# A change to a kernel

A Trainium2 kernel in Tile for eight cores. Each change is traced through the code before it is run; then its result is given, and at the end why.

## The inputs

From the reference program:

~~~python
kernel_name = 'mk_seq_postln_d1_jaxref_r8_e3c83c'
~~~

The reference program's inputs, by name, type and shape, before any split over the cores:

~~~text
L0_attn_hidden_states: bfloat16 [8, 512, 256]
L0_attn_W_qkvz: bfloat16 [256, 12288]
L0_attn_W_ba: bfloat16 [256, 64]
L0_attn_conv_weight: bfloat16 [8192, 4]
L0_attn_A_log: bfloat16 [32]
L0_attn_dt_bias: bfloat16 [32]
L0_attn_norm_weight: bfloat16 [128]
L0_attn_W_out: bfloat16 [4096, 256]
L0_ffn_W_up: bfloat16 [1024, 256]
L0_ffn_W_gate: bfloat16 [1024, 256]
L0_ffn_W_down: bfloat16 [256, 1024]
~~~

## The kernel

This version passes the check below.

~~~python
import concourse.bass as bass
import concourse.tile as tile
from concourse import mybir
BF = mybir.dt.bfloat16
F32 = mybir.dt.float32
ALU = mybir.AluOpType
AF = mybir.ActivationFunctionType
AX = mybir.AxisListType
NK, NV, D, S, C = 16, 32, 128, 512, 4
KHG = 2
NG = NK // KHG
HG = 2 * KHG
def input_shard_spec():
    return {"L0_attn_hidden_states": (("core_a", "core_b", "hbm"), None, None)}
def bc(ap, axis, n):
    a = ap.unsqueeze(axis)
    shp = list(a.shape)
    shp[axis] = n
    return a.to_broadcast(shp)
def kernel(tc, ins, outs):
    nc = tc.nc
    V, A, G, PE, SP = nc.vector, nc.scalar, nc.gpsimd, nc.tensor, nc.sync
    x_d = ins["L0_attn_hidden_states"]
    wq_d = ins["L0_attn_W_qkvz"]
    wba_d = ins["L0_attn_W_ba"]
    cw_d = ins["L0_attn_conv_weight"]
    al_d = ins["L0_attn_A_log"]
    dtb_d = ins["L0_attn_dt_bias"]
    nw_d = ins["L0_attn_norm_weight"]
    wo_d = ins["L0_attn_W_out"]
    wu_d, wg_d, wd_d = ins["L0_ffn_W_up"], ins["L0_ffn_W_gate"], ins["L0_ffn_W_down"]
    out = outs[0]
    from contextlib import ExitStack
    with ExitStack() as es:
        cst = es.enter_context(tc.tile_pool(name="cst", bufs=1))
        wrk = es.enter_context(tc.tile_pool(name="wrk", bufs=2))
        grp = es.enter_context(tc.tile_pool(name="grp", bufs=2))
        dr = es.enter_context(tc.tile_pool(name="dr", bufs=1, space=bass.MemoryType.DRAM))
        pp = es.enter_context(tc.tile_pool(name="pp", bufs=2, space=bass.MemoryType.PSUM))
        def ps(tag, dt=F32, n=512):
            if tag in "AB":
                tag = "F"
            return pp.tile([128, n], dt, tag=tag, name="ps" + tag, bufs={"F": 5, "I": 1, "S": 2}[tag])
        chain = [None]
        def ordered(i):
            if chain[0] is not None:
                tc.add_manual_dep(i.ins, chain[0].ins.name,
                                  mybir.DependencyInfo(mybir.DependencyClass.NoSync, mybir.DependencyReason.DATA),
                                  reason="act table order")
            chain[0] = i
            return i
        identf = cst.tile([128, 128], F32, name="identf")
        ident = cst.tile([128, 128], BF, name="ident")
        G.memset(identf[:], 1.0)
        G.affine_select(identf[:], identf[:], pattern=[[1, 128]], compare_op=ALU.is_equal,
                        fill=0.0, base=0, channel_multiplier=-1)
        V.tensor_copy(ident[:], identf[:])
        i32f = cst.tile([128, 32], F32, name="i32f")
        V.tensor_add(i32f[:], identf[:, 0:32], identf[:, 32:64])
        V.tensor_add(i32f[:], i32f[:], identf[:, 64:96])
        V.tensor_add(i32f[:], i32f[:], identf[:, 96:128])
        i32c = cst.tile([128, 32], BF, name="i32c")
        V.tensor_copy(i32c[:], i32f[:])
        eps6 = cst.tile([128, 1], F32, name="eps6")
        V.memset(eps6[:], 1e-6)
        eps5 = cst.tile([128, 1], F32, name="eps5")
        V.memset(eps5[:], 1e-5)
        onesf = cst.tile([128, 128], F32, name="onesf")
        V.memset(onesf[:], 1.0)
        one1 = cst.tile([128, 1], F32, name="one1")
        V.memset(one1[:], 1.0)
        selq = cst.tile([128, 4, 36], BF, name="selq")
        V.memset(selq[:], 0.0)
        V.memset(selq[:, 0, 32:33], 1.0)
        V.memset(selq[:, 1, 33:34], 1.0)
        V.memset(selq[:, 2, 0:2], 1.0)
        V.memset(selq[:, 3, 2:4], 1.0)
        sel1 = cst.tile([128, 16], BF, name="sel1")
        V.memset(sel1[:], 0.0)
        V.memset(sel1[:, 8:9], 1.0)
        msk = cst.tile([128, 5, 32], BF, name="msk")
        blk = cst.tile([128, 6, 32], F32, name="blk")
        for li in range(6):
            b = 1 << li
            nb = 128 // b
            full = wrk.tile([128, 128], F32, tag="mfull", name="mfull")
            V.memset(full[:], 1.0)
            G.affine_select(full[:], full[:], pattern=[[-b, nb], [0, b]], compare_op=ALU.is_ge,
                            fill=0.0, base=0, channel_multiplier=1)
            G.affine_select(full[:], full[:], pattern=[[b, nb], [0, b]], compare_op=ALU.is_ge,
                            fill=0.0, base=b - 1, channel_multiplier=-1)
            V.tensor_add(blk[:, li, :], full[:, 0:32], full[:, 32:64])
            V.tensor_add(blk[:, li, :], blk[:, li, :], full[:, 64:96])
            V.tensor_add(blk[:, li, :], blk[:, li, :], full[:, 96:128])
        lowf = wrk.tile([128, 128], F32, tag="mfull", name="lowf")
        V.memset(lowf[:], 1.0)
        G.affine_select(lowf[:], lowf[:], pattern=[[-1, 128]], compare_op=ALU.is_ge,
                        fill=0.0, base=-1, channel_multiplier=1)
        low = cst.tile([128, 32], F32, name="low")
        for q in range(4):
            V.tensor_copy(low[32 * q:32 * q + 32, :], lowf[32 * q:32 * q + 32, 32 * q:32 * q + 32])
        for li in range(5):
            m0 = wrk.tile([128, 32], F32, tag="m0", name="m0")
            V.tensor_sub(m0[:], blk[:, li + 1, :], blk[:, li, :])
            V.tensor_mul(m0[:], m0[:], low[:])
            V.tensor_sub(msk[:, li, :], i32f[:], m0[:])
        cmask = cst.tile([128, C, 128], BF, name="cmask")
        V.memset(cmask[:], 0.0)
        G.affine_select(cmask[:], cmask[:], pattern=[[0, C], [1, 128]], compare_op=ALU.is_ge,
                        fill=-1e30, base=0, channel_multiplier=-1)
        Ls, Rs = [], []
        for i in range(2):
            L = cst.tile([128, S], BF, name="L%d" % i)
            R = cst.tile([128, S], BF, name="R%d" % i)
            V.memset(L[:], 1.0)
            V.memset(R[:], 1.0)
            Ls.append(L)
            Rs.append(R)
        xtok = grp.tile([128, C, 256], BF, tag="og", name="xtok", bufs=3)
        SP.dma_start(xtok[:], x_d[0].rearrange("(c p) d -> p c d", p=128))
        wba = cst.tile([128, 2, 64], BF, name="wba")
        SP.dma_start(wba[:], wba_d.rearrange("(k p) n -> p k n", p=128))
        cwn = wrk.tile([64, 512], BF, tag="sq", name="cwn", bufs=4)
        SP.dma_start(cwn[:], cw_d.rearrange("(n p) j -> n (p j)", p=128))
        alog = cst.tile([32, 1], BF, name="alog")
        SP.dma_start(alog[:], al_d.rearrange("(h o) -> h o", o=1))
        dtb = cst.tile([32, 1], BF, name="dtb")
        SP.dma_start(dtb[:], dtb_d.rearrange("(h o) -> h o", o=1))
        nw = cst.tile([128, 1], BF, name="nw")
        SP.dma_start(nw[:], nw_d.rearrange("(h o) -> h o", o=1))
        wq_v = wq_d.rearrange("(k p) (h n) -> p k h n", p=128, h=NK)
        wo_v = wo_d.rearrange("(h p) n -> p h n", p=128)
        yacc = cst.tile([128, C, 256], F32, name="yacc")
        V.tensor_copy(yacc[:], xtok[:])
        xT = cst.tile([128, 2, S], BF, name="xT")
        for k in range(2):
            p = ps("B", BF)
            for c in range(C):
                PE.transpose(p[:, 128 * c:128 * c + 128], xtok[:, c, 128 * k:128 * k + 128], ident[:])
            V.tensor_copy(xT[:, k, :], p[:])
        cw = cst.tile([128, 64, 4], F32, name="cw")
        p = ps("B", BF)
        for j in range(4):
            PE.transpose(p[:, 64 * j:64 * j + 64], cwn[:, j:512:4], ident[0:64, 0:64])
        V.tensor_copy(cw[:].rearrange("p n j -> p j n"), p[:, 0:256].rearrange("p (j n) -> p j n", j=4))
        def project(w):
            p = ps("A")
            for k in range(2):
                PE.matmul(p[:], lhsT=w[:, k, :], rhs=xT[:, k, :], start=(k == 0), stop=(k == 1))
            return p
        npre = [0]
        def pre_tile(p):
            pre = wrk.tile([128, S + 4], BF, tag="pre", name="pre", bufs=3)
            G.memset(pre[:, 0:3], 0.0)
            if npre[0] % 2 == 0:
                A.activation(pre[:, 3:3 + S], p[:], AF.Copy)
            else:
                V.tensor_copy(pre[:, 3:3 + S], p[:])
            npre[0] += 1
            return pre
        def diags(n):
            dg = wrk.tile([128, 4, 128], BF, tag="dg", name="dg", bufs=3)
            G.affine_select(dg[:], bc(cw[:, n, :], 2, 128), pattern=[[0, 4], [1, 128]], compare_op=ALU.is_equal,
                            fill=0.0, base=0, channel_multiplier=-1)
            return dg
        nwf = cst.tile([128, 1], F32, name="nwf")
        V.tensor_copy(nwf[:], nw[:])
        dtbf = cst.tile([32, 1], F32, name="dtbf")
        negA = cst.tile([32, 1], F32, name="negA")
        wbr = cst.tile([128, 2, 2, NK, 2], BF, name="wbr")
        onesr = cst.tile([32, 128], F32, name="onesr")
        GLBh = cst.tile([128, NV, C], F32, name="GLBh")
        GLB = GLBh[:].rearrange("p h c -> p c h")
        sS = cst.tile([128, C, NV], F32, name="sS")
        beta = cst.tile([128, C, NV], F32, name="beta")
        lnbT = cst.tile([128, C, NV], F32, name="lnbT")
        ktS = cst.tile([128, C, NV], F32, name="ktS")
        gdec = cst.tile([128, C, NV], F32, name="gdec")
        gl_d = dr.tile([32, C], F32, name="gl_d")
        hml_d = dr.tile([NV, 2, 3, S], BF, name="hml_d")
        eq_d = dr.tile([NV, S], BF, name="eq_d")
        def gates():
            V.tensor_copy(dtbf[:], dtb[:])
            ordered(A.activation(negA[:], alog[:], AF.Exp))
            V.tensor_scalar(negA[:], negA[:], -1.0, None, ALU.mult)
            for w in range(2):
                V.tensor_copy(wbr[:, :, w, :, :],
                              wba[:].rearrange("p k (h w) -> p k h w", w=4)[:, :, :, 2 * w:2 * w + 2])
            wbf = wbr[:].rearrange("p k w h r -> p k w (h r)")
            pb = ps("I")
            pa = ps("S")
            for k in range(2):
                PE.matmul(pb[0:32, :], lhsT=wbf[:, k, 0, :], rhs=xT[:, k, :], start=(k == 0), stop=(k == 1))
            for k in range(2):
                PE.matmul(pa[0:32, :], lhsT=wbf[:, k, 1, :], rhs=xT[:, k, :], start=(k == 0), stop=(k == 1))
            ez = [grp.tile([128, 2, S], F32, tag="PA", name="e%d" % i, bufs=3) for i in range(2)]
            ta, tb, tcc = ez[0][0:32, 0, :], ez[0][0:32, 1, :], ez[1][0:32, 0, :]
            Q = ez[1][0:64, 1, :]
            rem = ez[0][64:96, 0, :]
            Gc = Q[0:32, :]
            def softplus(dst, src):
                ordered(A.activation(tb, src, AF.Abs))
                ordered(A.activation(tb, tb, AF.Exp, scale=-1.0))
                ordered(A.activation(tb, tb, AF.Ln, bias=one1[0:32, :]))
                V.scalar_tensor_tensor(dst, src, 0.0, tb, ALU.max, ALU.add)
            V.tensor_scalar(ta, pa[0:32, :], dtbf[:], None, ALU.add)
            softplus(tcc, ta)
            V.tensor_scalar(tcc, tcc, negA[:], None, ALU.mult)
            V.memset(onesr[:], 1.0)
            for c in range(C):
                V.tensor_tensor_scan(Gc[:, 128 * c:128 * c + 128], onesr[:], tcc[:, 128 * c:128 * c + 128],
                                     0.0, ALU.mult, ALU.add)
            SP.dma_start(gl_d[:], Gc.rearrange("h (c t) -> h c t", c=C)[:, :, 127])
            SP.dma_start(GLBh[:], gl_d[:].unsqueeze(0).to_broadcast([128, NV, C]))
            hml = grp.tile([64, 3, S], BF, tag="og", name="hml", bufs=3)
            rem = wrk.tile([32, S], F32, tag="rl", name="rem", bufs=1)[:]
            V.tensor_copy(hml[0:32, 0, :], Gc)
            V.tensor_sub(rem, Gc, hml[0:32, 0, :])
            V.tensor_copy(hml[0:32, 1, :], rem)
            V.tensor_sub(rem, rem, hml[0:32, 1, :])
            V.tensor_copy(hml[0:32, 2, :], rem)
            V.tensor_scalar(hml[32:64, :, :], hml[0:32, :, :], -1.0, None, ALU.mult)
            for q in range(2):
                SP.dma_start(hml_d[:, q], hml[32 * q:32 * q + 32, :, :])
            eqs = wrk.tile([32, S], BF, tag="sq", name="eqs", bufs=4)
            ordered(A.activation(eqs[:], Gc, AF.Exp))
            SP.dma_start(eq_d[:], eqs[:])
            V.tensor_scalar(ta, pb[0:32, :], -1.0, None, ALU.mult)
            softplus(tcc, ta)
            V.tensor_scalar(Q[32:64, :], tcc, -1.0, None, ALU.mult)
            QT = grp.tile([128, C, 64], F32, tag="og", name="QT", bufs=3)
            p = ps("I")
            for c in range(C):
                PE.transpose(p[:, 64 * c:64 * c + 64], Q[:, 128 * c:128 * c + 128], identf[0:64, 0:64])
            V.tensor_copy(QT[:], p[:, 0:256].rearrange("p (c t) -> p c t", c=C))
            V.tensor_copy(lnbT[:], QT[:, :, 32:64])
            ordered(A.activation(sS[:], QT[:, :, 0:32], AF.Exp))
            V.tensor_scalar(sS[:], sS[:], -1.0, None, ALU.mult)
            ordered(A.activation(beta[:], lnbT[:], AF.Exp))
            V.tensor_sub(ktS[:], GLB, QT[:, :, 0:32])
            ordered(A.activation(ktS[:], ktS[:], AF.Exp))
            ordered(A.activation(gdec[:], GLB, AF.Exp))
        bigbd = cst.tile([128, 5, 16, 128], BF, name="bigbd")
        TTFs = [bigbd[:, 0 + i] for i in range(2)]
        PBDs = [bigbd[:, 2 + i] for i in range(2)]
        TBD = bigbd[:, 4]
        TA = cst.tile([64, 16, 64], BF, name="TA")
        for i in (2, 4, 0, 3, 1):
            G.memset(bigbd[:, i], 0.0)
        G.memset(TA[:], 0.0)
        st = [dict() for _ in range(NG)]
        def stage_qkvz(g):
            d = st[g]
            kq = grp.tile([128, KHG, C, 2, 128], BF, tag="kq", name="kq", bufs=4)
            v = grp.tile([128, C, HG, 128], BF, tag="v", name="v", bufs=3)
            zs = grp.tile([128, HG, S], BF, tag="zs", name="zs", bufs=3)
            d["kq"], d["v"], d["zs"] = kq, v, zs
            wqk = wrk.tile([128, 2, KHG, 768], BF, tag="wqk", name="wqk")
            for k in range(2):
                SP.dma_start(wqk[:, k], wq_v[:, k, KHG * g:KHG * g + KHG, :])
            sqs = []
            units = []
            for w, (off, t0) in enumerate(((128, NK), (0, 0))):
                for kl in range(KHG):
                    units.append(("qk", kl, w, wqk[:, :, kl, off:off + 128], t0 + KHG * g + kl))
            for hl in range(HG):
                kl, r = hl // 2, hl % 2
                units.append(("v", hl, 0, wqk[:, :, kl, 256 + 128 * r:384 + 128 * r],
                              2 * NK + 2 * (KHG * g + kl) + r))
                units.append(("z", hl, 0, wqk[:, :, kl, 512 + 128 * r:640 + 128 * r], None))
            def proj(u):
                p = project(u[3])
                if u[0] == "z":
                    return p, None
                return pre_tile(p), diags(u[4])
            def conv(u, pre, dg):
                kind, a, w = u[0], u[1], u[2]
                if kind == "z":
                    ordered(A.activation(zs[:, a, :], pre[:], AF.Silu))
                    return
                p2 = ps("B")
                if kind == "qk":
                    for j in range(4):
                        PE.matmul(p2[:], lhsT=dg[:, j, :], rhs=pre[:, j:j + S], start=(j == 0), stop=(j == 3))
                    ordered(A.activation(kq[:, a, :, w, :], p2[:].rearrange("p (c t) -> p c t", c=C), AF.Silu))
                    sq = wrk.tile([128, C, 128], BF, tag="sq", name="sq", bufs=4)
                    G.tensor_tensor(sq[:], kq[:, a, :, w, :], kq[:, a, :, w, :], ALU.mult)
                    sqs.append(sq)
                    return
                for c in range(C):
                    for j in range(4):
                        PE.matmul(p2[:, 128 * c:128 * c + 128], lhsT=pre[:, 128 * c + j:128 * c + j + 128],
                                  rhs=dg[:, j, :], start=(j == 0), stop=(j == 3))
                ordered(A.activation(v[:, :, a, :], p2[:].rearrange("p (c d) -> p c d", c=C), AF.Silu))
            prev = None
            for i, u in enumerate(units):
                cur = (u,) + proj(u)
                if prev is not None:
                    conv(*prev)
                prev = cur
                if i == 9:
                    pq = ps("A")
                    for j, sq in enumerate(sqs):
                        PE.matmul(pq[0:36, :], lhsT=selq[:, j, :], rhs=sq[:], start=(j == 0), stop=(j == 3))
                    qk2 = wrk.tile([36, S], F32, tag="qk2", name="qk2")
                    V.tensor_copy(qk2[:], pq[0:36, :])
                    d["qk2"] = qk2
            conv(*prev)
        def stage_norm(g):
            d = st[g]
            qk2 = d["qk2"]
            ordered(A.activation(qk2[32:34, :], qk2[32:34, :], AF.Ln, bias=eps6[32:34, :]))
            rk = wrk.tile([34, S], BF, tag="rk", name="rk", bufs=1)
            ordered(A.activation(rk[32:34, :], qk2[32:34, :], AF.Exp, scale=-0.5))
            rk_d = dr.tile([KHG, S], BF, tag="rk_d", name="rk_d", bufs=2)
            SP.dma_start(rk_d[:], rk[32:34, :])
            RK = wrk.tile([128, KHG, S], BF, tag="RK", name="RK", bufs=1)
            SP.dma_start(RK[:], rk_d[:].unsqueeze(0).to_broadcast([128, KHG, S]))
            for kl in range(KHG):
                kv = d["kq"][:, kl, :, 0, :]
                V.tensor_mul(kv, kv, RK[:, kl, :].rearrange("p (c t) -> p c t", c=C))
            qe = wrk.tile([HG, S], BF, tag="qe", name="qe", bufs=4)
            V.tensor_scalar(qe[:], qk2[0:HG, :], 1.28e-4, 1.28e-10, ALU.mult, ALU.add)
            d["qe"] = qe
        def stage_prep(g):
            d = st[g]
            kq = d["kq"]
            hs = slice(HG * g, HG * g + HG)
            EQ = grp.tile([128, HG, S], BF, tag="EQ", name="EQ")
            d["EQ"] = EQ
            SP.dma_start(EQ[:], eq_d[hs, :].unsqueeze(0).to_broadcast([128, HG, S]))
            for k in range(KHG):
                for r in range(2):
                    eq = EQ[:, 2 * k + r, :].rearrange("p (c t) -> p c t", c=C)
                    V.tensor_mul(eq, eq, kq[:, k, :, 1, :])
            ktok = grp.tile([128, C, KHG, 128], BF, tag="ktok", name="ktok")
            d["ktok"] = ktok
            for k in range(KHG):
                pt = ps("B", BF)
                for c in range(C):
                    PE.transpose(pt[:, 128 * c:128 * c + 128], kq[:, k, c, 0, :], ident[:])
                A.activation(ktok[:, :, k, :], pt[:].rearrange("p (c d) -> p c d", c=C), AF.Copy)
        def stage_rows(g):
            L, R = Ls[g % 2], Rs[g % 2]
            for hl in range(HG):
                b0 = 32 * hl
                SP.dma_start(L[b0 + 3:b0 + 6, :], hml_d[HG * g + hl, 1])
                SP.dma_start(R[b0:b0 + 3, :], hml_d[HG * g + hl, 0])
        def stage_e(g):
            d = st[g]
            kq = d["kq"]
            L, R = Ls[g % 2], Rs[g % 2]
            PM = grp.tile([128, C, HG, 128], BF, tag="PM", name="PM")
            PA = grp.tile([128, C, HG, 128], BF, tag="PA", name="PA", bufs=3)
            d["PM"], d["PA"] = PM, PA
            for k in range(KHG):
                pes = [ps("A") for r in range(2)]
                for r in range(2):
                    PE.matmul(pes[r][:], lhsT=ident[:], rhs=cmask[:].rearrange("p c t -> p (c t)"),
                              start=True, stop=False)
                for c in range(C):
                    for r in range(2):
                        b0 = 32 * (2 * k + r)
                        cs = slice(128 * c, 128 * c + 128)
                        PE.matmul(pes[r][:, cs], lhsT=L[b0:b0 + 6, cs], rhs=R[b0:b0 + 6, cs],
                                  start=False, stop=(c == C - 1), tile_position=(b0, 0))
                Es = []
                for r in range(2):
                    hl = 2 * k + r
                    Eb = wrk.tile([128, 2, C, 128], BF, tag="Eb", name="Eb")
                    ordered(A.activation(Eb[:, 1], pes[r][:].rearrange("p (c t) -> p c t", c=C), AF.Exp))
                    for c in range(C):
                        ordered(A.activation(Eb[:, 0, c, :], pes[r][:, 128 * c:128 * c + 128], AF.Exp,
                                             bias=lnbT[:, c, HG * g + hl:HG * g + hl + 1]))
                    Es.append(Eb)
                for cp in range(2):
                    c2 = slice(2 * cp, 2 * cp + 2)
                    pk = ps("B")
                    pkv = pk[:].rearrange("p (c m t) -> p c m t", c=2, m=2)
                    for ci in range(2):
                        c = 2 * cp + ci
                        PE.matmul(pk[:, 256 * ci:256 * ci + 256], lhsT=kq[:, k, c, 0, :],
                                  rhs=kq[:, k, c, :, :], start=True, stop=True)
                    for r in range(2):
                        hl = 2 * k + r
                        V.tensor_mul(PM[:, c2, hl, :], pkv[:, :, 0, :], Es[r][:, 0, c2, :])
                        V.tensor_mul(PA[:, c2, hl, :], pkv[:, :, 1, :], Es[r][:, 1, c2, :])
            PMu = PM[:].rearrange("p c h t -> p (c h) t")
            PBD = PBDs[g % 2]
            for q in range(4):
                qs = slice(32 * q, 32 * q + 32)
                G.affine_select(PBD[qs, :, qs], PMu[qs, :, qs], pattern=[[0, 16], [1, 32]],
                                compare_op=ALU.not_equal, fill=1.0, base=0, channel_multiplier=-1)
        def stage_inv(g):
            d = st[g]
            PMu = d["PM"][:].rearrange("p c h t -> p (c h) t")
            PBD, TTF = PBDs[g % 2], TTFs[g % 2]
            T = None
            for li in range(5):
                pr = ps("I")
                for u in range(16):
                    PE.matmul(pr[:, 32 * u:32 * u + 32], lhsT=PBD[:, u, :], rhs=(i32c[:] if T is None else T[:, u, :]),
                              start=True, stop=True)
                Rm = wrk.tile([128, 16, 32], BF, tag="Rm", name="Rm")
                V.tensor_mul(Rm[:], pr[:].rearrange("p (u t) -> p u t", u=16), bc(msk[:, li, :], 1, 16))
                if T is None:
                    T = Rm
                else:
                    pt = ps("I")
                    for u in range(16):
                        PE.matmul(pt[:, 32 * u:32 * u + 32], lhsT=TBD[:, u, :], rhs=Rm[:, u, :], start=True, stop=True)
                    T = wrk.tile([128, 16, 32], BF, tag="T", name="T")
                    A.activation(T[:], pt[:].rearrange("p (u t) -> p u t", u=16), AF.Copy)
                TT = wrk.tile([128, 16, 32], BF, tag="TT", name="TT")
                V.transpose(TT[:].rearrange("p u t -> p (u t)"), T[:].rearrange("p u t -> p (u t)"))
                dst = TBD if li < 4 else TTF
                for q in range(4):
                    qs = slice(32 * q, 32 * q + 32)
                    eng = G if q == 0 else V
                    eng.tensor_copy(dst[qs, :, qs], TT[qs, :, :])
                yield
            pa2 = ps("I")
            for u in range(16):
                for q in (0, 2):
                    PE.matmul(pa2[32 * q + 32:32 * q + 64, 32 * u:32 * u + 32],
                              lhsT=PMu[32 * q:32 * q + 32, u, 32 * q + 32:32 * q + 64],
                              rhs=T[32 * q:32 * q + 32, u, :], start=True, stop=True,
                              tile_position=(32 * q, 32 * q + 32))
            yield
            A2 = wrk.tile([128, 16, 32], BF, tag="A2", name="A2", bufs=1)
            for q in (1, 3):
                A.activation(A2[32 * q:32 * q + 32, :, :],
                             pa2[32 * q:32 * q + 32, :].rearrange("p (u t) -> p u t", u=16), AF.Copy, scale=-1.0)
            po = ps("I")
            for u in range(16):
                for q in (0, 2):
                    q1 = slice(32 * q + 32, 32 * q + 64)
                    if q == 0:
                        PE.matmul(po[q1, 32 * u:32 * u + 32], lhsT=TT[q1, u, :], rhs=A2[q1, u, :],
                                  start=True, stop=True, tile_position=(32 * q + 32, 32 * q + 32))
                    PE.matmul(po[32 * q:32 * q + 32, 32 * u:32 * u + 32], lhsT=A2[q1, u, :], rhs=TT[q1, u, :],
                              start=True, stop=True, tile_position=(32 * q + 32, 32 * q))
            pov = po[:].rearrange("p (u t) -> p u t", u=16)
            for q in (0, 2):
                A.activation(TTF[32 * q:32 * q + 32, :, 32 * q + 32:32 * q + 64], pov[32 * q:32 * q + 32], AF.Copy)
            G.tensor_copy(TA[0:32, :, 0:32], T[0:32, :, :])
            G.tensor_copy(TA[32:64, :, 32:64], T[32:64, :, :])
            A.activation(TA[32:64, :, 0:32], pov[32:64], AF.Copy)
            yield
            A3 = wrk.tile([128, 16, 64], BF, tag="A3", name="A3", bufs=1)
            for hh in range(2):
                p3 = ps("I")
                for u in range(8):
                    PE.matmul(p3[64:128, 64 * u:64 * u + 64], lhsT=PMu[0:64, 8 * hh + u, 64:128],
                              rhs=TA[0:64, 8 * hh + u, :], start=True, stop=True, tile_position=(0, 64))
                A.activation(A3[64:128, 8 * hh:8 * hh + 8, :],
                             p3[64:128, :].rearrange("p (u t) -> p u t", u=8), AF.Copy, scale=-1.0)
            for hh in range(2):
                p4 = ps("I")
                for u in range(8):
                    PE.matmul(p4[0:64, 64 * u:64 * u + 64], lhsT=A3[64:128, 8 * hh + u, :],
                              rhs=TTF[64:128, 8 * hh + u, 64:128], start=True, stop=True, tile_position=(64, 0))
                A.activation(TTF[0:64, 8 * hh:8 * hh + 8, 64:128],
                             p4[0:64, :].rearrange("p (u t) -> p u t", u=8), AF.Copy)
        def stage_scan(g):
            d = st[g]
            kq, k0 = d["kq"], 0
            v, zs, EQ, ktok, PA, TTF = d["v"], d["zs"], d["EQ"], d["ktok"], d["PA"], TTFs[g % 2]
            og = grp.tile([128, HG, S], BF, tag="og", name="og", bufs=3)
            d["og"] = og
            hs = slice(HG * g, HG * g + HG)
            Sst = None
            h4 = lambda p_: p_[:].rearrange("p (h d) -> p h d", h=HG)
            for c in range(C):
                if c < C - 1:
                    kt = wrk.tile([128, KHG, 2, 128], BF, tag="kt", name="kt")
                    G.tensor_tensor(kt[:], bc(ktok[:, c, :, :], 2, 2),
                                    bc(ktS[:, c, hs].rearrange("p (k r) -> p k r", r=2), 3, 128), ALU.mult)
                    if Sst is not None:
                        Sd = wrk.tile([128, HG, 128], BF, tag="Sd", name="Sd")
                        G.tensor_tensor(Sd[:], Sst[:], bc(gdec[:, c, hs], 2, 128), ALU.mult)
                if Sst is not None:
                    U = wrk.tile([128, HG, 128], BF, tag="U", name="U")
                    pk2 = ps("S")
                    for k in range(KHG):
                        PE.matmul(pk2[:, 256 * k:256 * k + 256], lhsT=kq[:, k0 + k, c, 0, :],
                                  rhs=Sst[:, 2 * k:2 * k + 2, :], start=True, stop=True)
                    V.tensor_mul(U[:], h4(pk2), bc(sS[:, c, hs], 2, 128))
                    V.tensor_add(U[:], U[:], v[:, c, :, :])
                    Uu = U[:]
                else:
                    Uu = v[:, c, :, :]
                vn = wrk.tile([128, HG, 128], BF, tag="vn", name="vn")
                pv = ps("S")
                for hl in range(HG):
                    PE.matmul(pv[:, 128 * hl:128 * hl + 128], lhsT=TTF[:, c * HG + hl, :], rhs=Uu[:, hl, :],
                              start=True, stop=True)
                V.tensor_mul(vn[:], h4(pv), bc(beta[:, c, hs], 2, 128))
                if c < C - 1:
                    Sn = wrk.tile([128, HG, 128], BF, tag="Sn", name="Sn")
                    p5 = ps("S")
                    for hl in range(HG):
                        PE.matmul(p5[:, 128 * hl:128 * hl + 128], lhsT=kt[:, hl // 2, hl % 2, :], rhs=vn[:, hl, :],
                                  start=True, stop=True)
                    if Sst is None:
                        A.activation(Sn[:], h4(p5), AF.Copy)
                    else:
                        V.tensor_add(Sn[:], h4(p5), Sd[:])
                p6 = ps("S")
                for hl in range(HG):
                    o6 = p6[:, 128 * hl:128 * hl + 128]
                    if Sst is not None:
                        PE.matmul(o6, lhsT=Sst[:, hl, :], rhs=EQ[:, hl, 128 * c:128 * c + 128], start=True, stop=False)
                    PE.matmul(o6, lhsT=vn[:, hl, :], rhs=PA[:, c, hl, :], start=(Sst is None), stop=True)
                V.tensor_mul(og[:, :, 128 * c:128 * c + 128], h4(p6), zs[:, :, 128 * c:128 * c + 128])
                if c < C - 1:
                    Sst = Sn
                yield
        def stage_out(g):
            og = st[g]["og"]
            hs = slice(HG * g, HG * g + HG)
            wo = wrk.tile([128, HG, 256], BF, tag="wo", name="wo", bufs=1)
            SP.dma_start(wo[:], wo_v[:, hs, :])
            V.tensor_scalar(wo[:], wo[:], nwf[:], None, ALU.mult)
            pss = ps("A")
            for hl in range(HG):
                sq = wrk.tile([128, S], BF, tag="sq", name="sq", bufs=4)
                A.activation(sq[:], og[:, hl, :], AF.Square)
                PE.matmul(pss[0:HG, :], lhsT=sel1[:, 8 - hl:8 - hl + HG], rhs=sq[:], start=(hl == 0), stop=(hl == HG - 1))
            rl = wrk.tile([HG, S], F32, tag="rl", name="rl", bufs=1)
            V.scalar_tensor_tensor(rl[:], pss[0:HG, :], 1.0 / 128.0, st[g]["qe"][:], ALU.mult, ALU.add)
            ordered(A.activation(rl[:], rl[:], AF.Ln))
            rb_ = wrk.tile([HG, S], BF, tag="rb_", name="rb_", bufs=1)
            ordered(A.activation(rb_[:], rl[:], AF.Exp, scale=-0.5))
            r_d = dr.tile([HG, S], BF, tag="r_d", name="r_d", bufs=2)
            SP.dma_start(r_d[:], rb_[:])
            RB = grp.tile([128, HG, S], BF, tag="RB", name="RB", bufs=1)
            SP.dma_start(RB[:], r_d[:].unsqueeze(0).to_broadcast([128, HG, S]))
            V.tensor_mul(og[:], og[:], RB[:])
            for t2 in range(2):
                py = ps("B")
                for t in range(2):
                    tk = 2 * t2 + t
                    for hl in range(HG):
                        PE.matmul(py[:, 256 * t:256 * t + 256], lhsT=og[:, hl, 128 * tk:128 * tk + 128],
                                  rhs=wo[:, hl, :], start=(hl == 0), stop=(hl == HG - 1))
                V.tensor_add(yacc[:, 2 * t2:2 * t2 + 2, :], yacc[:, 2 * t2:2 * t2 + 2, :],
                             py[:].rearrange("p (t d) -> p t d", t=2))
        def exp_set():
            ordered(A.preload_act_table_set("natural_log_exp_and_others"))
        def weave(*gens):
            gens = list(gens)
            while gens:
                for x in list(gens):
                    try:
                        next(x)
                    except StopIteration:
                        gens.remove(x)
        wugT = cst.tile([128, 2, 2, 1024], BF, name="wugT")
        wuT, wgT = wugT[:, 0], wugT[:, 1]
        wdT = cst.tile([128, 8, 256], BF, name="wdT")
        fsc = cst.tile([128, 3], F32, name="fsc")
        sgd = cst.tile([128, 1], F32, name="sgd")
        def ffn_prep():
            wun = grp.tile([128, 8, 256], BF, tag="og", name="wun", bufs=3)
            SP.dma_start(wun[:], wu_d.rearrange("(e p) d -> p e d", p=128))
            wgn = grp.tile([128, 8, 256], BF, tag="og", name="wgn", bufs=3)
            SP.dma_start(wgn[:], wg_d.rearrange("(e p) d -> p e d", p=128))
            wdn = grp.tile([128, 2, 1024], BF, tag="og", name="wdn", bufs=3)
            SP.dma_start(wdn[:], wd_d.rearrange("(k p) e -> p k e", p=128))
            asum = cst.tile([128, 3], F32, name="asum")
            for i, t in enumerate((wun, wgn, wdn)):
                V.tensor_reduce(asum[:, i:i + 1], t[:].rearrange("p a b -> p (a b)"), axis=AX.X, op=ALU.add,
                                apply_absolute_value=True)
            p = ps("A")
            PE.matmul(p[:, 0:3], lhsT=onesf[:], rhs=asum[:], start=True, stop=True)
            V.tensor_scalar(fsc[:], p[:, 0:3], 1.0 / 262144.0, 1e-8, ALU.mult, ALU.add)
            fth = cst.tile([128, 3], F32, name="fth")
            fthn = cst.tile([128, 3], F32, name="fthn")
            V.tensor_scalar(fth[:], fsc[:], 0.5, None, ALU.mult)
            V.tensor_scalar(fthn[:], fsc[:], -0.5, None, ALU.mult)
            V.tensor_mul(sgd[:], fsc[:, 1:2], fsc[:, 2:3])
            for i, t in enumerate((wun, wgn, wdn)):
                fl = t[:].rearrange("p a b -> p (a b)")
                pos = grp.tile([128, 2048], BF, tag="RB", name="pos", bufs=1)
                V.tensor_scalar(pos[:], fl, fth[:, i:i + 1], None, ALU.is_gt)
                V.tensor_scalar(fl, fl, fthn[:, i:i + 1], None, ALU.is_lt)
                V.tensor_sub(fl, pos[:], fl)
            for t, dT in ((wun, wuT), (wgn, wgT)):
                for k in range(2):
                    for eh in range(2):
                        p = ps("B", BF)
                        for e in range(4):
                            PE.transpose(p[:, 128 * e:128 * e + 128], t[:, 4 * eh + e, 128 * k:128 * k + 128], ident[:])
                        A.activation(dT[:, k, 512 * eh:512 * eh + 512], p[:], AF.Copy)
            for e2 in range(4):
                p = ps("B", BF)
                for e in range(2):
                    for k in range(2):
                        PE.transpose(p[:, 256 * e + 128 * k:256 * e + 128 * k + 128],
                                     wdn[:, k, 128 * (2 * e2 + e):128 * (2 * e2 + e) + 128], ident[:])
                A.activation(wdT[:, 2 * e2:2 * e2 + 2, :], p[:].rearrange("p (e d) -> p e d", e=2), AF.Copy)
        exp_set()
        gates()
        stage_rows(0)
        stage_qkvz(0)
        exp_set()
        stage_norm(0)
        stage_e(0)
        stage_qkvz(1)
        for i in range(NG + 2):
            chains = []
            if i < NG:
                chains.append(stage_inv(i))
            if 1 <= i <= NG:
                chains.append(stage_scan(i - 1))
            weave(*chains)
            if i < NG:
                stage_prep(i)
            exp_set()
            if i + 1 < NG:
                stage_rows(i + 1)
                stage_norm(i + 1)
            if i >= 2:
                stage_out(i - 2)
            if i + 1 < NG:
                stage_e(i + 1)
            if i + 2 < NG:
                stage_qkvz(i + 2)
            if i == 0:
                ffn_prep()
        def layernorm(dst, src, nm):
            st = cst.tile([128, C, 6], F32, name=nm + "st")
            mv = cst.tile([128, C, 2], F32, name=nm + "mv")
            rs = cst.tile([128, C, 1], F32, name=nm + "rs")
            for c in range(C):
                V.bn_stats(st[:, c, :], src[:, c, :])
                V.bn_aggr(mv[:, c, :], st[:, c, :])
            ordered(A.activation(rs[:], mv[:, :, 1:2], AF.Ln, bias=eps5[:]))
            ordered(A.activation(rs[:], rs[:], AF.Exp, scale=-0.5))
            for c in range(C):
                V.tensor_scalar(dst[:, c, :], src[:, c, :], mv[:, c, 0:1], rs[:, c, :], ALU.subtract, ALU.mult)
        h1 = grp.tile([128, C, 256], F32, tag="v", name="h1", bufs=3)[:]
        y2 = grp.tile([128, C, 256], F32, tag="v", name="y2", bufs=3)[:]
        hids = [grp.tile([128, 4, S], BF, tag="zs", name="hid%d" % i, bufs=3) for i in range(2)]
        h1b = wrk.tile([128, C, 256], BF, tag="A3", name="h1b", bufs=1)[:]
        hT = wrk.tile([128, 2, S], BF, tag="rl", name="hT", bufs=1)[:]
        fin = grp.tile([128, C, 256], BF, tag="EQ", name="fin")[:]
        tok = ordered(A.preload_act_table_set("natural_log_exp_and_others"))
        layernorm(h1, yacc, "l1")
        V.tensor_copy(h1b, h1)
        for k in range(2):
            p = ps("B", BF)
            for c in range(C):
                PE.transpose(p[:, 128 * c:128 * c + 128], h1b[:, c, 128 * k:128 * k + 128], ident[:])
            V.tensor_copy(hT[:, k, :], p[:])
        for e in range(8):
            pu = ps("A")
            for k in range(2):
                PE.matmul(pu[:], lhsT=wuT[:, k, 128 * e:128 * e + 128], rhs=hT[:, k, :], start=(k == 0), stop=(k == 1))
            pg = ps("B")
            for k in range(2):
                PE.matmul(pg[:], lhsT=wgT[:, k, 128 * e:128 * e + 128], rhs=hT[:, k, :], start=(k == 0), stop=(k == 1))
            su = wrk.tile([128, S], BF, tag="sq", name="su", bufs=4)
            ordered(A.activation(su[:], pu[:], AF.Silu, scale=fsc[:, 0:1]))
            V.tensor_mul(hids[e // 4][:, e % 4, :], pg[:], su[:])
        for t2 in range(2):
            py = ps("S")
            for t in range(2):
                tk = 2 * t2 + t
                for e in range(8):
                    PE.matmul(py[:, 256 * t:256 * t + 256], lhsT=hids[e // 4][:, e % 4, 128 * tk:128 * tk + 128],
                              rhs=wdT[:, e, :], start=(e == 0), stop=(e == 7))
            V.scalar_tensor_tensor(y2[:, 2 * t2:2 * t2 + 2, :].rearrange("p t d -> p (t d)"), py[:], sgd[:],
                                   h1[:, 2 * t2:2 * t2 + 2, :].rearrange("p t d -> p (t d)"), ALU.mult, ALU.add)
        ordered(A.preload_act_table_set("natural_log_exp_and_others"))
        layernorm(fin, y2, "l2")
        every = bigbd[:, 0:4].rearrange("p a u t -> p (a u t)").rearrange("p (r f) -> p r f", r=8)
        with tc.collective(replica_groups=[list(range(8))], shared_outs=[every], sems=1) as cc:
            (recv,) = cc.sems
            cc.remote_dma_broadcast_einops(every, fin.rearrange("p c d -> p (c d)"), remote_sem=recv,
                                           repeat="R p f -> S p R f")
            cc.wait_inc(recv, 16, acquire=[every])
        for r in range(8):
            eng = SP if r % 2 == 0 else A
            eng.dma_start(out[r].rearrange("(c p) d -> p c d", p=128),
                          every[:, r, :].rearrange("p (c d) -> p c d", c=C))
~~~

## The check

Each version is built for the chip and then run in the instruction-level simulator with its race detector on. The run must end, and the outputs must be finite and agree with the reference within bounds. A version can fail by a data race, a semaphore race, a deadlock, NaN or inf, wrong values, a read of memory that it has not written, or a refusal by the build. The simulator fills memory that was never written with NaN and refuses most reads of bytes that still belong to an earlier tile. Tile gives a tile its slot at its first write; tiles of one tag take their slots in the order in which the code first writes them, while other ready work may be reordered; a deadlock over slots is found when the kernel is built.

## Change 1, to the kernel above

~~~diff
--- before.py
+++ after.py
@@ -49,6 +49,20 @@
                                   reason="act table order")
             chain[0] = i
             return i
+        xtok = grp.tile([128, C, 256], BF, tag="og", name="xtok", bufs=3)
+        SP.dma_start(xtok[:], x_d[0].rearrange("(c p) d -> p c d", p=128))
+        wba = cst.tile([128, 2, 64], BF, name="wba")
+        SP.dma_start(wba[:], wba_d.rearrange("(k p) n -> p k n", p=128))
+        cwn = wrk.tile([64, 512], BF, tag="sq", name="cwn", bufs=4)
+        SP.dma_start(cwn[:], cw_d.rearrange("(n p) j -> n (p j)", p=128))
+        alog = cst.tile([32, 1], BF, name="alog")
+        SP.dma_start(alog[:], al_d.rearrange("(h o) -> h o", o=1))
+        dtb = cst.tile([32, 1], BF, name="dtb")
+        SP.dma_start(dtb[:], dtb_d.rearrange("(h o) -> h o", o=1))
+        nw = cst.tile([128, 1], BF, name="nw")
+        SP.dma_start(nw[:], nw_d.rearrange("(h o) -> h o", o=1))
+        wq_v = wq_d.rearrange("(k p) (h n) -> p k h n", p=128, h=NK)
+        wo_v = wo_d.rearrange("(h p) n -> p h n", p=128)
         identf = cst.tile([128, 128], F32, name="identf")
         ident = cst.tile([128, 128], BF, name="ident")
         G.memset(identf[:], 1.0)
@@ -69,41 +83,15 @@
         V.memset(onesf[:], 1.0)
         one1 = cst.tile([128, 1], F32, name="one1")
         V.memset(one1[:], 1.0)
-        selq = cst.tile([128, 4, 36], BF, name="selq")
+        selq = cst.tile([128, 2, HG], BF, name="selq")
         V.memset(selq[:], 0.0)
-        V.memset(selq[:, 0, 32:33], 1.0)
-        V.memset(selq[:, 1, 33:34], 1.0)
-        V.memset(selq[:, 2, 0:2], 1.0)
-        V.memset(selq[:, 3, 2:4], 1.0)
+        for kl in range(KHG):
+            V.memset(selq[:, kl, 2 * kl:2 * kl + 2], 1.0)
+        onesb = cst.tile([128, 128], BF, name="onesb")
+        V.memset(onesb[:], 1.0)
         sel1 = cst.tile([128, 16], BF, name="sel1")
         V.memset(sel1[:], 0.0)
         V.memset(sel1[:, 8:9], 1.0)
-        msk = cst.tile([128, 5, 32], BF, name="msk")
-        blk = cst.tile([128, 6, 32], F32, name="blk")
-        for li in range(6):
-            b = 1 << li
-            nb = 128 // b
-            full = wrk.tile([128, 128], F32, tag="mfull", name="mfull")
-            V.memset(full[:], 1.0)
-            G.affine_select(full[:], full[:], pattern=[[-b, nb], [0, b]], compare_op=ALU.is_ge,
-                            fill=0.0, base=0, channel_multiplier=1)
-            G.affine_select(full[:], full[:], pattern=[[b, nb], [0, b]], compare_op=ALU.is_ge,
-                            fill=0.0, base=b - 1, channel_multiplier=-1)
-            V.tensor_add(blk[:, li, :], full[:, 0:32], full[:, 32:64])
-            V.tensor_add(blk[:, li, :], blk[:, li, :], full[:, 64:96])
-            V.tensor_add(blk[:, li, :], blk[:, li, :], full[:, 96:128])
-        lowf = wrk.tile([128, 128], F32, tag="mfull", name="lowf")
-        V.memset(lowf[:], 1.0)
-        G.affine_select(lowf[:], lowf[:], pattern=[[-1, 128]], compare_op=ALU.is_ge,
-                        fill=0.0, base=-1, channel_multiplier=1)
-        low = cst.tile([128, 32], F32, name="low")
-        for q in range(4):
-            V.tensor_copy(low[32 * q:32 * q + 32, :], lowf[32 * q:32 * q + 32, 32 * q:32 * q + 32])
-        for li in range(5):
-            m0 = wrk.tile([128, 32], F32, tag="m0", name="m0")
-            V.tensor_sub(m0[:], blk[:, li + 1, :], blk[:, li, :])
-            V.tensor_mul(m0[:], m0[:], low[:])
-            V.tensor_sub(msk[:, li, :], i32f[:], m0[:])
         cmask = cst.tile([128, C, 128], BF, name="cmask")
         V.memset(cmask[:], 0.0)
         G.affine_select(cmask[:], cmask[:], pattern=[[0, C], [1, 128]], compare_op=ALU.is_ge,
@@ -116,22 +104,6 @@
             V.memset(R[:], 1.0)
             Ls.append(L)
             Rs.append(R)
-        xtok = grp.tile([128, C, 256], BF, tag="og", name="xtok", bufs=3)
-        SP.dma_start(xtok[:], x_d[0].rearrange("(c p) d -> p c d", p=128))
-        wba = cst.tile([128, 2, 64], BF, name="wba")
-        SP.dma_start(wba[:], wba_d.rearrange("(k p) n -> p k n", p=128))
-        cwn = wrk.tile([64, 512], BF, tag="sq", name="cwn", bufs=4)
-        SP.dma_start(cwn[:], cw_d.rearrange("(n p) j -> n (p j)", p=128))
-        alog = cst.tile([32, 1], BF, name="alog")
-        SP.dma_start(alog[:], al_d.rearrange("(h o) -> h o", o=1))
-        dtb = cst.tile([32, 1], BF, name="dtb")
-        SP.dma_start(dtb[:], dtb_d.rearrange("(h o) -> h o", o=1))
-        nw = cst.tile([128, 1], BF, name="nw")
-        SP.dma_start(nw[:], nw_d.rearrange("(h o) -> h o", o=1))
-        wq_v = wq_d.rearrange("(k p) (h n) -> p k h n", p=128, h=NK)
-        wo_v = wo_d.rearrange("(h p) n -> p h n", p=128)
-        yacc = cst.tile([128, C, 256], F32, name="yacc")
-        V.tensor_copy(yacc[:], xtok[:])
         xT = cst.tile([128, 2, S], BF, name="xT")
         for k in range(2):
             p = ps("B", BF)
@@ -245,13 +217,10 @@
         PBDs = [bigbd[:, 2 + i] for i in range(2)]
         TBD = bigbd[:, 4]
         TA = cst.tile([64, 16, 64], BF, name="TA")
-        for i in (2, 4, 0, 3, 1):
-            G.memset(bigbd[:, i], 0.0)
-        G.memset(TA[:], 0.0)
         st = [dict() for _ in range(NG)]
         def stage_qkvz(g):
             d = st[g]
-            kq = grp.tile([128, KHG, C, 2, 128], BF, tag="kq", name="kq", bufs=4)
+            kq = grp.tile([128, KHG, C, 2, 128], BF, tag="kq", name="kq", bufs=3)
             v = grp.tile([128, C, HG, 128], BF, tag="v", name="v", bufs=3)
             zs = grp.tile([128, HG, S], BF, tag="zs", name="zs", bufs=3)
             d["kq"], d["v"], d["zs"] = kq, v, zs
@@ -283,7 +252,7 @@
                     for j in range(4):
                         PE.matmul(p2[:], lhsT=dg[:, j, :], rhs=pre[:, j:j + S], start=(j == 0), stop=(j == 3))
                     ordered(A.activation(kq[:, a, :, w, :], p2[:].rearrange("p (c t) -> p c t", c=C), AF.Silu))
-                    sq = wrk.tile([128, C, 128], BF, tag="sq", name="sq", bufs=4)
+                    sq = wrk.tile([128, C, 128], BF, tag="qsq" if w else "ksq", name="sq", bufs=2)
                     G.tensor_tensor(sq[:], kq[:, a, :, w, :], kq[:, a, :, w, :], ALU.mult)
                     sqs.append(sq)
                     return
@@ -300,28 +269,25 @@
                 prev = cur
                 if i == 9:
                     pq = ps("A")
-                    for j, sq in enumerate(sqs):
-                        PE.matmul(pq[0:36, :], lhsT=selq[:, j, :], rhs=sq[:], start=(j == 0), stop=(j == 3))
-                    qk2 = wrk.tile([36, S], F32, tag="qk2", name="qk2")
-                    V.tensor_copy(qk2[:], pq[0:36, :])
-                    d["qk2"] = qk2
+                    for j in range(KHG):
+                        PE.matmul(pq[0:HG, :], lhsT=selq[:, j, :], rhs=sqs[KHG + j][:],
+                                  start=(j == 0), stop=(j == KHG - 1))
+                    qe = wrk.tile([HG, S], BF, tag="qe", name="qe", bufs=4)
+                    V.tensor_scalar(qe[:], pq[0:HG, :], 1.28e-4, 1.28e-10, ALU.mult, ALU.add)
+                    d["qe"] = qe
+            d["ksq"] = sqs[0:KHG]
             conv(*prev)
         def stage_norm(g):
             d = st[g]
-            qk2 = d["qk2"]
-            ordered(A.activation(qk2[32:34, :], qk2[32:34, :], AF.Ln, bias=eps6[32:34, :]))
-            rk = wrk.tile([34, S], BF, tag="rk", name="rk", bufs=1)
-            ordered(A.activation(rk[32:34, :], qk2[32:34, :], AF.Exp, scale=-0.5))
-            rk_d = dr.tile([KHG, S], BF, tag="rk_d", name="rk_d", bufs=2)
-            SP.dma_start(rk_d[:], rk[32:34, :])
             RK = wrk.tile([128, KHG, S], BF, tag="RK", name="RK", bufs=1)
-            SP.dma_start(RK[:], rk_d[:].unsqueeze(0).to_broadcast([128, KHG, S]))
             for kl in range(KHG):
+                p = ps("A")
+                PE.matmul(p[:], lhsT=onesb[:], rhs=d["ksq"][kl][:], start=True, stop=True)
+                lk = wrk.tile([128, S], F32, tag="lk", name="lk", bufs=1)
+                ordered(A.activation(lk[:], p[:], AF.Ln, bias=eps6[:]))
+                ordered(A.activation(RK[:, kl, :], lk[:], AF.Exp, scale=-0.5))
                 kv = d["kq"][:, kl, :, 0, :]
                 V.tensor_mul(kv, kv, RK[:, kl, :].rearrange("p (c t) -> p c t", c=C))
-            qe = wrk.tile([HG, S], BF, tag="qe", name="qe", bufs=4)
-            V.tensor_scalar(qe[:], qk2[0:HG, :], 1.28e-4, 1.28e-10, ALU.mult, ALU.add)
-            d["qe"] = qe
         def stage_prep(g):
             d = st[g]
             kq = d["kq"]
@@ -536,7 +502,10 @@
             SP.dma_start(r_d[:], rb_[:])
             RB = grp.tile([128, HG, S], BF, tag="RB", name="RB", bufs=1)
             SP.dma_start(RB[:], r_d[:].unsqueeze(0).to_broadcast([128, HG, S]))
-            V.tensor_mul(og[:], og[:], RB[:])
+            st[g]["RB"], st[g]["wo"] = RB, wo
+        def stage_out2(g):
+            og, RB, wo = st[g]["og"], st[g]["RB"], st[g]["wo"]
+            G.tensor_tensor(og[:], og[:], RB[:], ALU.mult)
             for t2 in range(2):
                 py = ps("B")
                 for t in range(2):
@@ -600,14 +569,46 @@
                         PE.transpose(p[:, 256 * e + 128 * k:256 * e + 128 * k + 128],
                                      wdn[:, k, 128 * (2 * e2 + e):128 * (2 * e2 + e) + 128], ident[:])
                 A.activation(wdT[:, 2 * e2:2 * e2 + 2, :], p[:].rearrange("p (e d) -> p e d", e=2), AF.Copy)
+        msk = cst.tile([128, 5, 32], BF, name="msk")
+        yacc = cst.tile([128, C, 256], F32, name="yacc")
+        V.tensor_copy(yacc[:], xtok[:])
+        def late_consts():
+            blk = cst.tile([128, 6, 32], F32, name="blk")
+            for li in range(6):
+                b = 1 << li
+                nb = 128 // b
+                full = wrk.tile([128, 128], F32, tag="mfull", name="mfull")
+                V.memset(full[:], 1.0)
+                G.affine_select(full[:], full[:], pattern=[[-b, nb], [0, b]], compare_op=ALU.is_ge,
+                                fill=0.0, base=0, channel_multiplier=1)
+                G.affine_select(full[:], full[:], pattern=[[b, nb], [0, b]], compare_op=ALU.is_ge,
+                                fill=0.0, base=b - 1, channel_multiplier=-1)
+                V.tensor_add(blk[:, li, :], full[:, 0:32], full[:, 32:64])
+                V.tensor_add(blk[:, li, :], blk[:, li, :], full[:, 64:96])
+                V.tensor_add(blk[:, li, :], blk[:, li, :], full[:, 96:128])
+            lowf = wrk.tile([128, 128], F32, tag="mfull", name="lowf")
+            V.memset(lowf[:], 1.0)
+            G.affine_select(lowf[:], lowf[:], pattern=[[-1, 128]], compare_op=ALU.is_ge,
+                            fill=0.0, base=-1, channel_multiplier=1)
+            low = cst.tile([128, 32], F32, name="low")
+            for q in range(4):
+                V.tensor_copy(low[32 * q:32 * q + 32, :], lowf[32 * q:32 * q + 32, 32 * q:32 * q + 32])
+            for li in range(5):
+                m0 = wrk.tile([128, 32], F32, tag="m0", name="m0")
+                V.tensor_sub(m0[:], blk[:, li + 1, :], blk[:, li, :])
+                V.tensor_mul(m0[:], m0[:], low[:])
+                V.tensor_sub(msk[:, li, :], i32f[:], m0[:])
         exp_set()
         gates()
         stage_rows(0)
         stage_qkvz(0)
         exp_set()
+        for i in (2, 4, 0, 3, 1):
+            G.memset(bigbd[:, i], 0.0)
+        G.memset(TA[:], 0.0)
         stage_norm(0)
         stage_e(0)
-        stage_qkvz(1)
+        late_consts()
         for i in range(NG + 2):
             chains = []
             if i < NG:
@@ -615,19 +616,20 @@
             if 1 <= i <= NG:
                 chains.append(stage_scan(i - 1))
             weave(*chains)
+            if i + 1 < NG:
+                stage_qkvz(i + 1)
             if i < NG:
                 stage_prep(i)
             exp_set()
+            if i >= 2:
+                stage_out(i - 2)
             if i + 1 < NG:
                 stage_rows(i + 1)
                 stage_norm(i + 1)
+                stage_e(i + 1)
             if i >= 2:
-                stage_out(i - 2)
-            if i + 1 < NG:
-                stage_e(i + 1)
-            if i + 2 < NG:
-                stage_qkvz(i + 2)
-            if i == 0:
+                stage_out2(i - 2)
+            if i == 1:
                 ffn_prep()
         def layernorm(dst, src, nm):
             st = cst.tile([128, C, 6], F32, name=nm + "st")
~~~

### Trace

1. Hunks in order.
 - Input DMAs (`xtok`, `wba`, `cwn`, `alog`, `dtb`, `nw`) move above the constants. Tags touched: `og`, `sq`.
 - `selq` shrinks to [128, 2, 4]; `onesb` is new. The `msk`/`blk`/`low` block and `yacc` move out.
 - The zeroing of `bigbd` and `TA` moves to after `stage_qkvz(0)`.
 - Tag `kq` goes from 4 buffers to 3. The q/k squares move from tag `sq` to tags `ksq` and `qsq`, 2 buffers each.
 - The `qk2` path is replaced: q sums go straight to `qe`. `stage_norm` uses a ones matmul in a PSUM "F" tile, `lk` and `RK`, with no DRAM trip.
 - `stage_out` is split in two. `stage_out2` does `G.tensor_tensor(og, og, RB)` and the output matmuls.
 - `late_consts()` holds the mask code and is called after `stage_e(0)`.
 - Loop: `stage_qkvz(i + 1)` follows the weave, `stage_out(i - 2)` precedes the norm, `stage_out2(i - 2)` follows `stage_e`, and `ffn_prep()` runs at `i == 1` instead of `i == 0`.

2. Moved DMAs: does anything read them early? `xtok` is read by the transposes into `xT` and by `V.tensor_copy(yacc[:], xtok[:])`, both later in the code. `cwn` is read by the `cw` transposes, and `ident` is written before those. Tile orders each pair by its semaphores. `yacc` is first added to in `stage_out2`, after its copy. Closed.

3. `selq`: 2 rows of `HG` = 4 columns. `kl = 0` sets columns 0:2 and `kl = 1` sets 2:4. The matmul writes `pq[0:HG]` from `sqs[KHG + j]`, indices 2 and 3. The units are (k, kl 0), (k, kl 1), (q, kl 0), (q, kl 1), so indices 2 and 3 are the q squares. Unit 3 is convolved when i = 4, well before `i == 9`, so the list holds 4 entries. Rows 2k and 2k+1 get the q sum of key head k, as before. The operands are bf16 in SBUF with 128 rows on both sides, and `V.tensor_scalar` has one PSUM input.

4. `stage_norm`: the ones matrix gives every partition the column sum of k squared. `Ln` with `eps6`, then `Exp` at scale -0.5, gives the same factor that the broadcast used to carry. `lk` is [128, 512] F32, written whole before it is read. `RK[:, kl, :]` is written before its multiply. The `ksq` pair from `stage_qkvz(1)` replaces the group-0 pair after `stage_norm(0)`, so two buffers serve. Correct values.

5. Could the late zeroing reach live data? The memsets come after `stage_qkvz(0)` and before `stage_e(0)`, whose `affine_select` writes the diagonal blocks of `PBDs[0]`. `TBD`, `TTFs` and `TA` are first written in `stage_inv(0)`, later still. `msk` is first read in `stage_inv(0)`, after `late_consts()`. Each write precedes its read.

6. Does `kq` with 3 buffers hold? At i = 2 `stage_qkvz(3)` needs the slot of `kq(0)`, whose last reader is `stage_scan(0)` at i = 1. `v` and `zs` with 3 buffers behave alike. Space: `kq` gives back 4 KiB, `qk2` 4 KiB and `rk` 1 KiB; `ksq`, `qsq` and `lk` take 6 KiB and `onesb` 256 bytes. The total does not grow from these.

7. `stage_out2`: `G.tensor_tensor(og[:], og[:], RB[:], ALU.mult)` has only SBUF operands, legal since the Trainium skill's PSUM page bars GpSimd only from PSUM. `wo` and `RB` have one buffer each and are used up within the same iteration, before the next `stage_out`. Fine.

8. Tag `og`, 3 slots, in write order: `xtok`, `hml`, `QT`, then what? Before the change, `ffn_prep` ran at i = 0, so `wun`, `wgn`, `wdn` came next, with the first three tiles finished. Now at i = 1 the weave runs `stage_scan(0)`, which writes `og(0)`. `stage_out(i - 2)` needs i >= 2, so at the end of i = 1 `og(0)` is still live: its remaining readers are the `Square` activations of `stage_out(0)` and the multiply and matmuls of `stage_out2(0)`, both at i = 2. Then `ffn_prep` asks for three more tiles of the tag.
 - Slots: `og(0)` one, `wun` two, `wgn` three. `wdn` has none.

9. Can `wun` or `wgn` free a slot before `wdn` is written? Their last readers are the `PE.transpose` calls into `wuT` and `wgT`. Those follow the in-place `V.tensor_sub(fl, pos[:], fl)`, which needs `fth` and `fthn`, computed from `fsc`. `fsc` comes from `PE.matmul(p[:, 0:3], lhsT=onesf[:], rhs=asum[:], ...)`, which reads all three columns of `asum`. Column 2 is the `V.tensor_reduce` of `wdn`. So `wun` and `wgn` both outlive the first write of `wdn`.

10. Can `og(0)` be freed by reordering, by running `stage_out(0)` and `stage_out2(0)` ahead of the stuck `wdn` DMA? Several things need checking.
 - PSUM tag "F": `ps("A")` and `ps("B")` both map to it. The "F" tile `p` of `ffn_prep` is first written by the matmul on `asum`, which waits for `wdn`.
 - In code order the next "F" tiles are `project` and conv tiles of `stage_qkvz(3)`, then `pss` of `stage_out(0)`, then `py` of `stage_out2(0)`.
 - Tiles of one tag get first writes in code order. So `pss` and `py` cannot be first written before `p` of `ffn_prep`, even though "F" has 5 slots.
 - Without `pss` there is no `rl`, no `rb_`, no `RB`, and no final read of `og(0)`.
 - A second closure: the `RB` tag has one buffer, and `pos` of `ffn_prep` is first written before `RB(0)`.

11. The cycle is therefore: `wdn` waits for a slot; `og(0)` is released after `stage_out2(0)`; that needs `RB(0)` and "F" tiles queued behind `pos` and `p`; these need `fsc`, which needs `wdn`. The other two slots close on `wdn` as well. Nothing outside the loop releases an `og` slot, as `xtok`, `hml` and `QT` are already spent. The wait does not depend on timing.

12. Remaining: `stage_out` now precedes `stage_norm` on the `ordered` chain. All its `Ln`/`Exp` fall after `exp_set()`, so the table set is unchanged. The collective tail is untouched.

13. Weighing: the arithmetic of the new norm, the late zeroing, the buffer cuts and the split of `stage_out` all close. The one fault is moving `ffn_prep` to `i == 1`, where four tiles with overlapping lives contend for the three `og` slots and none can end first. It holds on every schedule and is met in slot allocation at build time, before any value is computed. The forecast is a deadlock.

Verdict before the run: it deadlocks (chance of passing: 3 in 100).

### Result

The version deadlocked.

~~~text
concourse.bass_interp.DeadlockException: Deadlock detected!
Tile wo_3660 (needed by I-3661, InstDMACopy from kernel.py::489) is waiting for a slot of tag 'wo' (without tag= or offset=, a tile's tag is its name) of pool 'wrk' (bufs=1); all of that tag's slots are held by wo_2842.
Tile wdn_2083 (needed by I-2084, InstDMACopy from kernel.py::539) is waiting for a slot of tag 'og' of pool 'grp' (bufs=3); all of that tag's slots are held by og_1332, wgn_2081, wun_2079.
Tile EQ_3640 (needed by I-3641, InstDMACopy from kernel.py::297) is waiting for a slot of tag 'EQ' (without tag= or offset=, a tile's tag is its name) of pool 'grp' (bufs=2); all of that tag's slots are held by EQ_1948, EQ_2822.
Tile pre_2676 (needed by I-2677, InstMemset from kernel.py::126) is waiting for a slot of tag 'pre' (without tag= or offset=, a tile's tag is its name) of pool 'wrk' (bufs=3); all of that tag's slots are held by pre_2636, pre_2644, pre_2660.
Tile dg_2679 (needed by I-2680, InstTensorScalarAffineSelect from kernel.py::135) is waiting for a slot of tag 'dg' (without tag= or offset=, a tile's tag is its name) of pool 'wrk' (bufs=3); all of that tag's slots are held by dg_2639, dg_2647, dg_2663.
Tile wqk_4266 (needed by I-4267, InstDMACopy from kernel.py::229) is waiting for a slot of tag 'wqk' (without tag= or offset=, a tile's tag is its name) of pool 'wrk' (bufs=2); all of that tag's slots are held by wqk_2630, wqk_3448.
Tile psS_2356 (needed by I-2357, InstMatmult from kernel.py::452) is waiting for a slot of tag 'S' of pool 'pp' (bufs=2); all of that tag's slots are held by psS_2223, psS_2297.
If the tiles on a line above must be live at the same time, raise bufs= for their tag or give some of them another tag.
Core 0, ins I-2088, InstTensorReduce from kernel.py::542 deadlocked waiting for instruction I-2084, InstDMACopy from kernel.py::539 to complete in instruction I-2088
[cut]
~~~

## Trying a fix

Steps 8 to 11 found it: `wdn_2083` lacks an `og` slot beside `og_1332`, `wun_2079` and `wgn_2081`. The repair must run `ffn_prep()` before `stage_scan(0)` first writes its `og`; only the guard `if i == 1:` has to go back.

~~~diff
--- before.py
+++ after.py
@@ -630,5 +630,5 @@
             if i >= 2:
                 stage_out2(i - 2)
-            if i == 1:
+            if i == 0:
                 ffn_prep()
         def layernorm(dst, src, nm):
~~~

At i = 0 the three `og` slots pass from `xtok`, `hml` and `QT` to the three weights, and `og(0)` comes after them. `pos` and the F tiles also precede group 0's output work without needing it. No tile or byte is added. `qe` peaks at 4 live tiles in 4 slots, and `kq` fits in 3. The remaining risk is a second fault, in the later stages, that the deadlock hid. Chance of passing: 90 in 100.

The patched version passed the check.

The run confirms that `if i == 0:` cures the fault for the check, in the simulator, as no chip ran it. It gives up only the later place of `ffn_prep`. The rest of the change passed together, no hunk alone. The cause's "must run `ffn_prep()` before `stage_scan(0)`" is too strong: by the slot count, a fourth buffer for tag `og` would also break the cycle, at 4 KiB per partition.

## Why change 1 failed

The deciding rule, stated under "The check", is that a tile gets its slot at its first write, and tiles of one tag are first written in code order. So the output work of group 0 cannot overtake `ffn_prep` to free a slot. Before the change `ffn_prep` came ahead of every `og` that `stage_scan` writes, when all earlier tiles of the tag were spent.

On a chip. The build stops while the instructions are being ordered, so no program exists and nothing reaches a chip.

The trace in hindsight. Steps 8 and 9 hold and, with the conclusion of step 10, decide the case, and the run of the patched version agrees with them.

Step 10 is false in "the next "F" tiles are `project` and conv tiles of `stage_qkvz(3)`, then `pss`". `ffn_prep` itself comes next with 8 + 4 = 12 transpose tiles from `ps("B", BF)`, and `stage_prep(2)` takes two more between `stage_qkvz(3)` and `pss`. The list also leaves out `pq` of `stage_qkvz(3)` and, between `pss` and `py`, two tiles of `stage_norm(3)` and eight of `stage_e(3)`. The conclusion stands, since `pss` and `py` still come after `p`.

Step 11 is false in "these need `fsc`" as far as `p` goes: `fsc` is computed from `p`, and the matmul into `p` waits on `asum`, whose third column needs `wdn`. Only `pos` needs `fsc`. The cycle closes on `wdn` all the same.

The deadlock left the new norm, the late zeroing and the buffer cuts open. The patched version keeps them all and passed, which settles them together for the simulator.

To carry over. When a block that takes several slots of a shared tag moves to another loop trip, list which tiles of that tag are live there, and check whether the block can finish any of its own tiles before it needs its last one, or whether a tile already live can be released by work that does not queue behind the block. It deadlocks when the slots run out and neither holds.
